# A change to a kernel

A Trainium2 kernel in Tile for eight cores. Each change is traced through the code before it is run; then its result is given, and at the end why.

## The inputs

From the reference program:

~~~python
kernel_name = 'mk_xattn_seq_d1_seqx_r2_6139e0'
~~~

The reference program's inputs, by name, type and shape, before any split over the cores:

~~~text
x: bfloat16 [4, 1024, 512]
ctx_1024: bfloat16 [4, 1024, 512]
L0_xattn_qkv_w: bfloat16 [1536, 512]
L0_xattn_sa_out_w: bfloat16 [512, 512]
L0_xattn_sa_out_b: bfloat16 [512]
L0_xattn_r_w1: bfloat16 [128, 512]
L0_xattn_r_b1: bfloat16 [128]
L0_xattn_r_w2: bfloat16 [1, 128]
L0_xattn_r_b2: bfloat16 [1]
L0_xattn_ca_in_w: bfloat16 [1536, 512]
L0_xattn_ca_in_b: bfloat16 [1536]
L0_xattn_ca_out_w: bfloat16 [512, 512]
L0_xattn_ca_out_b: bfloat16 [512]
L0_xattn_ff_w1: bfloat16 [2048, 512]
L0_xattn_ff_b1: bfloat16 [2048]
L0_xattn_ff_w2: bfloat16 [512, 2048]
L0_xattn_ff_b2: bfloat16 [512]
L0_xattn_n1_g: bfloat16 [512]
L0_xattn_n1_b: bfloat16 [512]
L0_xattn_n2_g: bfloat16 [512]
L0_xattn_n2_b: bfloat16 [512]
L0_xattn_n3_g: bfloat16 [512]
L0_xattn_n3_b: bfloat16 [512]
~~~

## The kernel

This version passes the check below.

~~~python
from contextlib import ExitStack
import concourse.bass as bass
import concourse.tile as tile
from concourse import mybir
from concourse.kernels.custom_comms.mesh import tile_mesh_allgather_device
F32 = mybir.dt.float32
BF = mybir.dt.bfloat16
ACTF = mybir.ActivationFunctionType
ALU = mybir.AluOpType
ENG = mybir.EngineType
EPS = 1e-5
P = "L0_xattn_"
def input_shard_spec():
    return {"ctx_1024": (("core_a", "core_b"), None, None)}
PACK2 = [("r_b1", 1), ("r_w2", 1), ("n2_g", 4), ("n2_b", 4), ("n3_g", 4), ("n3_b", 4), ("ca_in_b", 12),
         ("ff_b1", 16)]
COL = 0.513e-3
def step(pe=0.0, post=(), deps=(), sets=None, mm=0, sc=0, pts=0, free=False):
    return dict(pe=pe, post=post, deps=deps, sets=sets, mm=mm, sc=sc, pts=pts, free=free)
class Sched:
    PTS = 9
    def __init__(self, t0):
        self.eng = {k: t0 for k in "TADP"}
        self.done = {}
        self.mm = [t0, t0]
        self.sc = [t0, t0, t0]
        self.live = 0
        self.tasks = []
    def add(self, gen, prio):
        self.tasks.append([gen, prio, next(gen), 0.0])
    def start(self, task):
        d = task[2]
        if any(k not in self.done for k in d["deps"]) or (d["pts"] and self.live + d["pts"] > self.PTS):
            return None
        r = max([self.done[k] for k in d["deps"]] + [0.0 if d["free"] else task[3]]) + 0.15
        if d["mm"]:
            r = max(r, self.mm[-2] + 0.1)
        if d["sc"]:
            r = max(r, self.sc[-3] + 0.1, self.sc[-2] - 0.2 if d["sc"] == 2 else 0.0)
        if d["pe"]:
            return max(r, self.eng["T"])
        return max([r] + [self.eng[c[0][0]] for c in d["post"] if c[0][0] != "*"])
    def emit(self, task, t):
        d = task[2]
        end = t + d["pe"]
        if d["pe"]:
            self.eng["T"] = end
        choice = 0
        fin = end
        rel = end
        for chain in d["post"]:
            u = end + 0.1
            for k, (e, dur) in enumerate(chain):
                if e == "*":
                    fd, fa = max(u, self.eng["D"]) + dur[0], max(u, self.eng["A"]) + dur[1]
                    choice = 0 if fd <= fa else 1
                    e, u = ("D", fd) if choice == 0 else ("A", fa)
                else:
                    u = max(u, self.eng[e]) + dur
                self.eng[e] = u
                if d["sc"] == 2 and e == "A":
                    self.sc += [u - dur / 2, u]
                if k == 0:
                    rel = max(rel, u)
                u += 0.1
            fin = max(fin, u)
        if d["mm"]:
            self.mm.append(rel)
        if d["sc"] == 1:
            self.sc.append(rel)
        self.live += d["pts"]
        task[3] = fin
        if d["sets"] is not None:
            self.done[d["sets"]] = fin
        try:
            task[2] = task[0].send(choice)
        except StopIteration:
            self.tasks.remove(task)
    def run(self):
        while self.tasks:
            now = self.eng["T"]
            best = None
            for task in self.tasks:
                t = self.start(task)
                if t is None:
                    continue
                key = (max(t, now + 0.05), task[1])
                if best is None or key < best[0]:
                    best = (key, task, t)
            assert best is not None, "schedule is stuck"
            self.emit(best[1], best[2])
def kernel(tc, ins, outs):
    nc = tc.nc
    out = outs[0]
    x = ins["x"]
    ctx = ins["ctx_1024"]
    W = {k[len(P):]: v for k, v in ins.items() if k.startswith(P)}
    pid = nc.partition_id()
    bidx = pid // 2
    h = pid % 2
    with ExitStack() as es:
        cp = es.enter_context(tc.tile_pool(name="cp", bufs=1))
        wk = es.enter_context(tc.tile_pool(name="wk", bufs=3))
        scp = es.enter_context(tc.tile_pool(name="scp", bufs=3, space=bass.MemoryType.PSUM))
        mmp = es.enter_context(tc.tile_pool(name="mmp", bufs=2, space=bass.MemoryType.PSUM))
        def sc_tile(dt=F32):
            return scp.tile([128, 1024 if dt == F32 else 2048], dt, tag="sc", name="sc")
        def mm_tile(dt=F32):
            return mmp.tile([128, 512 if dt == F32 else 1024], dt, tag="mm", name="mm")
        es.enter_context(tc.manual_schedule(engines={ENG.PE, ENG.Activation, ENG.SP, ENG.DVE, ENG.Pool}))
        xall = wk.tile([128, 4, 2, 512], BF, name="xall", tag="big8", bufs=2)
        xv = x.rearrange("b (s j p) d -> b j p s d", j=2, p=128)
        clk = [2.2]
        F = Sched(1.0)
        def arrive(key, us):
            clk[0] += us + 0.2
            F.done[key] = clk[0] + 1.8
        def load_x(s0, s1):
            for s in range(s0, s1):
                arrive(("x", s), 0.75)
            for j, hh in ((0, h), (1, 1 - h)):
                nc.sync.dma_start(out=xall[:, s0:s1, j, :],
                                  in_=xv[bass.ds(bidx, 1), bass.ds(hh, 1)][0, 0][:, s0:s1, :])
        def wT(name, rows, r0=0, tname=None):
            src = W[name]
            t = cp.tile([128, src.shape[1] // 128, rows], BF, name=tname or name)
            nc.sync.dma_start_transpose(out=t[:], in_=src[r0:r0 + rows, :])
            arrive(tname or name, 1.8 * rows * src.shape[1] / (512 * 512))
            return t
        def load_rows(eng, names, tname):
            t = cp.tile([64, 128], BF, name=tname)
            o = 0
            for name, n in names:
                src = W[name] if name != "r_w2" else W[name][0]
                eng.dma_start(out=t[o:o + n, :], in_=src.rearrange("(c p) -> c p", p=128))
                col[name] = (o, n)
                o += n
            return t, o
        load_x(0, 1)
        col = {}
        o = 0
        for name, n in PACK2:
            col[name] = (o, n)
            o += n
        pro1, np1 = load_rows(nc.scalar, [("n1_g", 4), ("n1_b", 4)], "pro1")
        def brow(name, lo, n):
            t = cp.tile([128, n], BF, name=name + "_b%d" % lo)
            nc.gpsimd.dma_start(out=t[:], in_=W[name][lo:lo + n].partition_broadcast(128))
            return t
        pro2, np2 = load_rows(nc.scalar, PACK2, "pro2")
        rb2b = cp.tile([128, 1], BF, name="rb2b")
        nc.scalar.dma_start(out=rb2b[:], in_=W["r_b2"][0:1].partition_broadcast(128))
        F.done["par2"] = 11.0
        wkT = wT("qkv_w", 512, 512, "wkT")
        wqT = wT("qkv_w", 512, 0, "wqT")
        load_x(1, 2)
        wvT = wT("qkv_w", 512, 1024, "wvT")
        x0 = wk.tile([128, 8, 512], BF, name="x0", tag="big8", bufs=2)
        x0v = x[0].rearrange("(t p) d -> p t d", p=128)
        for q in range(2):
            nc.sync.dma_start(out=x0[:, 4 * q:4 * q + 4, :], in_=x0v[:, 4 * q:4 * q + 4, :])
            arrive(("x0", q), 1.6)
        load_x(2, 4)
        rw1T = wT("r_w1", 128)
        ctxT = cp.tile([128, 4, 1024], BF, name="ctxT")
        nc.sync.dma_start_transpose(out=ctxT[:], in_=ctx[0])
        arrive("ctx", 3.6)
        cvT = wT("ca_in_w", 512, 1024, "cvT")
        soT = wT("sa_out_w", 512)
        coT = wT("ca_out_w", 512)
        ckT = wT("ca_in_w", 512, 512, "ckT")
        cqT = wT("ca_in_w", 512, 0, "cqT")
        f1T = wT("ff_w1", 2048)
        f2T = wT("ff_w2", 512)
        ones = cp.tile([128, 512], BF, name="ones")
        nc.vector.memset(ones[:], 1.0)
        mhalf = cp.tile([128, 8], F32, name="mhalf")
        nc.vector.memset(mhalf[:], -0.5)
        hc = cp.tile([128, 2], F32, name="hc")
        nc.vector.memset(hc[:, 0:1], 0.0)
        nc.vector.memset(hc[:, 1:2], 1.0)
        ident = cp.tile([128, 128], BF, name="ident")
        nc.gpsimd.affine_select(out=ident[:], in_=ones[:, 0:128], pattern=[[1, 128]], compare_op=ALU.is_equal,
                                fill=0.0, base=0, channel_multiplier=-1)
        msk = cp.tile([128, 2, 128], BF, name="msk")
        nc.gpsimd.affine_select(out=msk[:, 0, :], in_=ones[:, 0:128], pattern=[[1, 128]], compare_op=ALU.is_ge,
                                fill=0.0, base=0, channel_multiplier=-1)
        ii = cp.tile([128, 4], F32, name="ii")
        nc.gpsimd.iota(ii[:], pattern=[[256, 4]], base=1, channel_multiplier=1, allow_small_or_imprecise_dtypes=True)
        hcol = cp.tile([128, 1], F32, name="hcol")
        nc.vector.tensor_copy(out=hcol[:], in_=hc[:, bass.ds(h, 1)])
        nc.vector.tensor_scalar(out=msk[:, 1, :], in0=ones[:, 0:128], scalar1=hcol[:], scalar2=None, op0=ALU.mult)
        rowinv = cp.tile([128, 4], F32, name="rowinv")
        nc.vector.scalar_tensor_tensor(out=rowinv[:], in0=hcol[:].to_broadcast([128, 4]), scalar=128.0, in1=ii[:],
                                       op0=ALU.mult, op1=ALU.add)
        nc.vector.reciprocal(out=rowinv[:], in_=rowinv[:])
        warm = sc_tile()
        for i in range(18):
            nc.tensor.matmul(warm[:, 0:512], lhsT=ones[:, 0:128], rhs=ones[:], start=True, stop=True)
        par = cp.tile([128, 64], F32, name="par")
        def params(pro, n, o):
            pp = mm_tile(BF)
            nc.tensor.transpose(pp[:, 0:n], pro[0:n, :], ident[0:n, 0:n])
            nc.vector.tensor_copy(out=par[:, o:o + n], in_=pp[:, 0:n])
        def pc(name, base=8):
            return par[:, base + col[name][0]:base + col[name][0] + col[name][1]]
        g1, b1n, rb1, rw2 = pc("n1_g", 0), pc("n1_b", 0), pc("r_b1"), pc("r_w2")
        g2, b2n, g3, b3n = pc("n2_g"), pc("n2_b"), pc("n3_g"), pc("n3_b")
        cibf, fb1 = pc("ca_in_b"), pc("ff_b1")
        def ln_stats(srcs, name):
            n = len(srcs)
            st = wk.tile([128, n, 6], F32, name="st" + name, tag="st%d" % n)
            mv = wk.tile([128, n, 2], F32, name="mv" + name, tag="mv%d" % n)
            for i, s in enumerate(srcs):
                nc.vector.bn_stats(out=st[:, i, :], in_=s)
            for i in range(n):
                nc.vector.bn_aggr(out=mv[:, i, :], in_=st[:, i, :])
            ve = wk.tile([128, n], F32, name="ve" + name, tag="ve%d" % n)
            nc.vector.tensor_scalar(out=ve[:], in0=mv[:, :, 1], scalar1=EPS, scalar2=None, op0=ALU.add)
            rs = wk.tile([128, n], F32, name="rs" + name, tag="rs%d" % n)
            nc.gpsimd.tensor_tensor(out=rs[:], in0=ve[:], in1=mhalf[:, 0:n], op=ALU.pow)
            return mv, rs
        def normalize(dst, src, mv, rs, i):
            nc.vector.tensor_scalar(out=dst, in0=src, scalar1=mv[:, i, 0:1], scalar2=rs[:, i:i + 1],
                                    op0=ALU.subtract, op1=ALU.mult)
        KT = cp.tile([128, 4, 8, 128], BF, name="KT")
        QT = cp.tile([128, 4, 4, 128], BF, name="QT")
        Va = cp.tile([128, 8, 16, 33], BF, name="Va")
        VM = cp.tile([128, 8, 528], BF, name="VM")
        KcT = cp.tile([128, 4, 1024], BF, name="KcT")
        QcT = cp.tile([128, 4, 4, 128], BF, name="QcT")
        Vc = cp.tile([128, 8, 16, 33], BF, name="Vc")
        res = cp.tile([128, 4, 512], F32, name="res")
        denall = cp.tile([128, 2, 4, 16], F32, name="denall")
        nc.gpsimd.memset(Va[:, :, :, 32:33], 1.0)
        def evac(eng, dst, src):
            if eng == 0:
                nc.vector.tensor_copy(out=dst, in_=src)
            else:
                nc.scalar.copy(out=dst, in_=src)
        xns = {}
        def g_ln1(s):
            yield step(post=[[("D", 1.6), ("P", 0.67)]], deps=[("x", s)])
            mv, rs = ln_stats([xall[:, s, j, :] for j in range(2)], "l1%d" % s)
            yield step(post=[[("D", 0.65)]], sets=("xn", s))
            if s % 2 == 0:
                xns[s // 2] = wk.tile([128, 2, 2, 512], BF, name="xn", tag="w4", bufs=2)
            xn = xns[s // 2]
            for j in range(2):
                normalize(xn[:, s % 2, j, :], xall[:, s, j, :], mv, rs, j)
        rst = {}
        def g_rstats():
            st = cp.tile([128, 4, 6], F32, name="rst")
            mv0 = cp.tile([128, 8, 2], F32, name="mv0")
            sq = cp.tile([128, 2, 4], F32, name="rsq")
            for i in range(4):
                yield step(post=[[("A", 1.25)]], deps=[("x0", 0)], sets=("rsA", i))
                junk = wk.tile([128, 512], BF, name="junk", tag="a1", bufs=5)
                nc.scalar.activation(out=junk[:], in_=x0[:, i, :], func=ACTF.Copy, accum_out=sq[:, 0, i:i + 1])
                junk2 = wk.tile([128, 512], BF, name="junk", tag="a1", bufs=5)
                nc.scalar.activation(out=junk2[:], in_=x0[:, i, :], func=ACTF.Square, accum_out=sq[:, 1, i:i + 1])
                yield step(post=[[("D", 0.75)]], deps=[("x0", 1)], free=True, sets=("rsD", i))
                nc.vector.bn_stats(out=st[:, i, :], in_=x0[:, 4 + i, :])
                nc.vector.bn_aggr(out=mv0[:, 4 + i, :], in_=st[:, i, :])
            yield step(post=[[("D", 0.9), ("P", 1.65)]], deps=[("rsA", 3)])
            nc.vector.tensor_scalar(out=sq[:], in0=sq[:], scalar1=1.0 / 512, scalar2=None, op0=ALU.mult)
            nc.vector.tensor_copy(out=mv0[:, 0:4, 0], in_=sq[:, 0, :])
            m2 = cp.tile([128, 4], F32, name="m2")
            nc.vector.tensor_tensor(out=m2[:], in0=sq[:, 0, :], in1=sq[:, 0, :], op=ALU.mult)
            nc.vector.tensor_tensor(out=mv0[:, 0:4, 1], in0=sq[:, 1, :], in1=m2[:], op=ALU.subtract)
            ve = cp.tile([128, 8], F32, name="ve0")
            nc.vector.tensor_scalar(out=ve[:], in0=mv0[:, :, 1], scalar1=EPS, scalar2=None, op0=ALU.add)
            rs0 = cp.tile([128, 8], F32, name="rs0")
            nc.gpsimd.tensor_tensor(out=rs0[:], in0=ve[:], in1=mhalf[:], op=ALU.pow)
            rst["mv"], rst["rs"] = mv0, rs0
        def g_proj(s):
            yield step(pe=0.6, post=[[("D", 0.64)], [("A", 0.9)]], deps=[("xn", s), "par1"], mm=1, sets=("xT", s))
            xn = xns[s // 2][:, s % 2]
            xT = wk.tile([128, 4, 2, 128], BF, name="xT", tag="xT", bufs=2)
            pt = mm_tile(BF)
            for dc in range(4):
                for j in range(2):
                    nc.tensor.transpose(pt[:, (dc * 2 + j) * 128:(dc * 2 + j + 1) * 128],
                                        xn[:, j, dc * 128:(dc + 1) * 128], ident[:])
            for dc in range(4):
                src = pt[:, dc * 256:(dc + 1) * 256].rearrange("p (a b) -> p a b", a=2)
                if dc % 2:
                    nc.scalar.activation(out=xT[:, dc], in_=src, func=ACTF.Identity, scale=g1[:, dc:dc + 1],
                                         bias=b1n[:, dc:dc + 1])
                else:
                    nc.vector.tensor_scalar(out=xT[:, dc], in0=src, scalar1=g1[:, dc:dc + 1],
                                            scalar2=b1n[:, dc:dc + 1], op0=ALU.mult, op1=ALU.add)
            xT_ = [("xT", s)]
            for op in range(2):
                e = yield step(pe=2048 * COL, post=[[("*", (0.6, 0.48))]], deps=xT_ + ["wkT"], mm=1, sets=("K", s, op),
                               free=True)
                ps = mm_tile()
                for o2 in range(2):
                    oc = 2 * op + o2
                    for dc in range(4):
                        nc.tensor.matmul(ps[:, o2 * 256:o2 * 256 + 256], lhsT=wkT[:, dc, oc * 128:(oc + 1) * 128],
                                         rhs=xT[:, dc], start=dc == 0, stop=dc == 3)
                dst = KT[:, 2 * op:2 * op + 2, 2 * s:2 * s + 2, :].rearrange("p a b c -> p a (b c)")
                evac(e, dst, ps[:, 0:512].rearrange("p (a b) -> p a b", a=2))
            e = yield step(pe=2048 * COL, post=[[("*", (0.6, 0.48))]], deps=xT_ + ["wqT"], mm=1, sets=("Q", s), free=True)
            ps = mm_tile()
            for oc in range(4):
                for dc in range(4):
                    nc.tensor.matmul(ps[:, oc * 128:oc * 128 + 128], lhsT=wqT[:, dc, oc * 128:(oc + 1) * 128],
                                     rhs=xT[:, dc, 0, :], start=dc == 0, stop=dc == 3)
            evac(e, QT[:, :, s, :], ps[:, 0:512].rearrange("p (a b) -> p a b", a=4))
            for j in range(2):
                e = yield step(pe=2048 * COL, post=[[("*", (0.6, 0.48))]], deps=xT_ + ["wvT"], mm=1, sets=("V", s, j),
                               free=True)
                pos = 2 * s + j
                ps = mm_tile()
                for dc in range(4):
                    nc.tensor.matmul(ps[:, 0:512], lhsT=xT[:, dc, j, :], rhs=wvT[:, dc, :], start=dc == 0, stop=dc == 3)
                evac(e, Va[:, pos, :, 0:32], ps[:, 0:512].rearrange("p (a b) -> p a b", a=16))
        kpos = cp.tile([128, 4, 2], F32, name="kpos")
        nkeep = cp.tile([128, 4], F32, name="nkeep")
        usc = cp.tile([128, 4], F32, name="usc")
        def hilo(src, n, name):
            t = cp.tile([128, n, 2, 16], BF, name="hl" + name)
            l = cp.tile([128, n, 16], F32, name="hll" + name)
            nc.vector.tensor_copy(out=t[:, :, 0, :], in_=src)
            nc.vector.tensor_tensor(out=l[:], in0=src, in1=t[:, :, 0, :], op=ALU.subtract)
            nc.vector.tensor_copy(out=t[:, :, 1, :], in_=l[:])
            return t
        def g_router():
            yield from g_rstats()
            yield step(pe=1.0, post=[[("D", 2.2)]], deps=["par2"], mm=1)
            mv0, rs0 = rst["mv"], rst["rs"]
            rb2 = cp.tile([128, 1], F32, name="rb2")
            nc.vector.tensor_copy(out=rb2[:], in_=rb2b[:])
            rw = cp.tile([128, 2, 8], F32, name="rw")
            nc.vector.tensor_scalar(out=rw[:, 0, :], in0=rs0[:], scalar1=1.0 / 64, scalar2=None, op0=ALU.mult)
            nc.vector.scalar_tensor_tensor(out=rw[:, 1, :], in0=rw[:, 0, :], scalar=-1.0, in1=mv0[:, :, 0],
                                           op0=ALU.mult, op1=ALU.mult)
            wts = cp.tile([128, 2, 8, 4], BF, name="wts")
            nc.vector.memset(wts[:], 0.0)
            hi = cp.tile([128, 2, 8], BF, name="hi")
            lo = cp.tile([128, 2, 8], F32, name="lo")
            nc.vector.tensor_copy(out=hi[:], in_=rw[:])
            nc.vector.tensor_tensor(out=lo[:], in0=rw[:], in1=hi[:], op=ALU.subtract)
            for b in range(2):
                pr = slice(64 * b, 64 * b + 64)
                nc.vector.tensor_copy(out=wts[pr, :, :, b], in_=hi[pr])
                nc.vector.tensor_copy(out=wts[pr, :, :, 2 + b], in_=lo[pr])
            ps = mm_tile()
            v = ps[:, 0:128].rearrange("p (c t k) -> p c t k", c=4, t=8)
            first = True
            for dc in range(4):
                for t in range(8):
                    nc.tensor.matmul(v[:, dc, t, :], lhsT=x0[:, t, dc * 128:(dc + 1) * 128], rhs=wts[:, 0, t, :],
                                     start=first, stop=False, skip_group_check=True)
                    first = False
                nc.tensor.matmul(ps[:, dc * 32:dc * 32 + 32], lhsT=ones[:, 0:128],
                                 rhs=wts[:, 1].rearrange("p a b -> p (a b)"),
                                 start=False, stop=True, skip_group_check=True)
            xb = cp.tile([128, 4, 8, 4], F32, name="xb")
            nc.vector.tensor_copy(out=xb[:].rearrange("p a b c -> p (a b c)"), in_=ps[:, 0:128])
            xbs = cp.tile([128, 4, 8, 2], F32, name="xbs")
            nc.vector.tensor_tensor(out=xbs[:], in0=xb[:, :, :, 0:2], in1=xb[:, :, :, 2:4], op=ALU.add)
            xbf = xbs[:].rearrange("p a b c -> p a (b c)")
            nc.vector.tensor_tensor(out=xbf, in0=xbf, in1=g1.unsqueeze(2).to_broadcast([128, 4, 16]), op=ALU.mult)
            nc.vector.tensor_tensor(out=xbf, in0=xbf, in1=b1n.unsqueeze(2).to_broadcast([128, 4, 16]), op=ALU.add)
            xbh = hilo(xbf, 4, "x")
            yield step(pe=0.6, post=[[("D", 1.4)]], deps=["r_w1"], mm=1)
            ps = mm_tile()
            for oc in range(4):
                for dc in range(4):
                    nc.tensor.matmul(ps[:, oc * 32:oc * 32 + 32], lhsT=wkT[:, dc, oc * 128:(oc + 1) * 128],
                                     rhs=xbh[:, dc, :, :], start=dc == 0, stop=dc == 3)
            brs = cp.tile([128, 4, 2, 16], F32, name="brs")
            nc.vector.tensor_copy(out=brs[:].rearrange("p a b c -> p (a b c)"), in_=ps[:, 0:128])
            br = cp.tile([128, 4, 16], F32, name="br")
            nc.vector.tensor_tensor(out=br[:], in0=brs[:, :, 0, :], in1=brs[:, :, 1, :], op=ALU.add)
            brh = hilo(br[:], 4, "b")
            yield step(pe=0.6, post=[[("D", 1.4)]], deps=["r_w1"], mm=1)
            ps = mm_tile()
            for oc in range(4):
                nc.tensor.matmul(ps[:, 0:32], lhsT=rw1T[:, oc, :], rhs=brh[:, oc, :, :], start=oc == 0, stop=oc == 3)
            hds = cp.tile([128, 32], F32, name="hds")
            nc.vector.tensor_copy(out=hds[:], in_=ps[:, 0:32])
            hd = cp.tile([128, 1, 16], F32, name="hd")
            nc.vector.tensor_tensor(out=hd[:, 0, :], in0=hds[:, 0:16], in1=hds[:, 16:32], op=ALU.add)
            nc.vector.tensor_scalar(out=hd[:, 0, :], in0=hd[:, 0, :], scalar1=rb1, scalar2=0.0, op0=ALU.add, op1=ALU.max)
            nc.vector.tensor_scalar(out=hd[:, 0, :], in0=hd[:, 0, :], scalar1=rw2, scalar2=None, op0=ALU.mult)
            hdh = hilo(hd[:], 1, "h")
            yield step(pe=0.6, post=[[("D", 3.0)]], mm=1, sets="keep")
            ps = mm_tile()
            nc.tensor.matmul(ps[:, 0:32], lhsT=ones[:, 0:128], rhs=hdh[:, 0, :, :], start=True, stop=True)
            rsb = cp.tile([128, 32], F32, name="rsb")
            nc.vector.tensor_copy(out=rsb[:], in_=ps[:, 0:32])
            rr = cp.tile([128, 16], F32, name="rr")
            nc.vector.scalar_tensor_tensor(out=rr[:], in0=rsb[:, 0:16], scalar=rb2[:], in1=rsb[:, 16:32],
                                           op0=ALU.add, op1=ALU.add)
            nc.vector.tensor_scalar(out=rr[:], in0=rr[:], scalar1=0.0, scalar2=None, op0=ALU.is_gt)
            kt = cp.tile([128, 4, 2], F32, name="kt")
            for b in range(2):
                pr = slice(64 * b, 64 * b + 64)
                nc.vector.tensor_copy(out=kt[pr].rearrange("p a b -> p (a b)"),
                                      in_=rr[pr, :].rearrange("p (t b) -> p t b", b=2)[:, :, b])
            kd = cp.tile([128, 4], F32, name="kd")
            nc.vector.tensor_tensor(out=kd[:], in0=kt[:, :, 1], in1=kt[:, :, 0], op=ALU.subtract)
            nc.vector.tensor_scalar(out=kd[:], in0=kd[:], scalar1=hcol[:], scalar2=None, op0=ALU.mult)
            nc.vector.tensor_tensor(out=kpos[:, :, 0], in0=kt[:, :, 0], in1=kd[:], op=ALU.add)
            nc.vector.tensor_tensor(out=kpos[:, :, 1], in0=kt[:, :, 1], in1=kd[:], op=ALU.subtract)
            nc.vector.tensor_scalar(out=nkeep[:], in0=kpos[:, :, 0], scalar1=-1.0, scalar2=1.0, op0=ALU.mult, op1=ALU.add)
            nc.vector.tensor_tensor(out=usc[:], in0=nkeep[:], in1=rowinv[:], op=ALU.mult)
        VS = cp.tile([128, 3, 16, 32], BF, name="VS")
        VMh = {}
        def mask_V(s):
            for j in range(2):
                pos = 2 * s + j
                nc.vector.tensor_scalar(out=VM[:, pos, :], in0=Va[:, pos].rearrange("p a b -> p (a b)"),
                                        scalar1=kpos[:, s, j:j + 1], scalar2=None, op0=ALU.mult)
            t = wk.tile([128, 528], BF, name="VMh", tag="VMh", bufs=2)
            nc.vector.tensor_scalar(out=t[:], in0=VM[:, 2 * s + 1, :], scalar1=hcol[:], scalar2=None, op0=ALU.mult)
            VMh[s] = t
            nc.gpsimd.tensor_tensor(out=res[:, s, :], in0=xall[:, s, 0, :], in1=sob[:], op=ALU.add)
            if s < 3:
                nc.gpsimd.tensor_tensor(out=VS[:, s], in0=Va[:, 2 * s, :, 0:32], in1=Va[:, 2 * s + 1, :, 0:32], op=ALU.add)
                if s:
                    nc.gpsimd.tensor_tensor(out=VS[:, s], in0=VS[:, s], in1=VS[:, s - 1], op=ALU.add)
        def g_U(s):
            yield step(post=[[("D", 0.85)], [("P", 3.4)]], deps=["keep", ("V", s, 0), ("V", s, 1)], sets=("M", s))
            mask_V(s)
            yield step(pe=1536 * COL, post=[[("D", 0.66)]], mm=1, sets=("U", s))
            ps = mm_tile()
            nc.tensor.matmul(ps[:], lhsT=msk[:, 0, :], rhs=Va[:, 2 * s, :, 0:32], start=True, stop=False)
            if s:
                nc.tensor.matmul(ps[:], lhsT=ones[:, 0:128], rhs=VS[:, s - 1], start=False, stop=False)
            nc.tensor.matmul(ps[:], lhsT=msk[:, 1, :], rhs=Va[:, 2 * s + 1, :, 0:32], start=False, stop=True)
            U = wk.tile([128, 512], BF, name="U", tag="U", bufs=2)
            U_t[s] = U
            nc.vector.tensor_scalar(out=U[:], in0=ps[:], scalar1=usc[:, s:s + 1], scalar2=None, op0=ALU.mult)
        def g_crossK(oc):
            for half in range(2):
                e = yield step(pe=2048 * COL, post=[[("*", (0.66, 0.57))]], deps=["ctx", "ckT", "par2"], mm=1,
                               sets=("Kc", oc, half), free=True)
                ps = mm_tile()
                for dc in range(4):
                    nc.tensor.matmul(ps[:], lhsT=ckT[:, dc, oc * 128:(oc + 1) * 128],
                                     rhs=ctxT[:, dc, 512 * half:512 * half + 512], start=dc == 0, stop=dc == 3)
                dst, bk = KcT[:, oc, 512 * half:512 * half + 512], cibf[:, 4 + oc:5 + oc]
                if e:
                    nc.scalar.activation(out=dst, in_=ps[:], func=ACTF.Identity, bias=bk)
                else:
                    nc.vector.tensor_scalar(out=dst, in0=ps[:], scalar1=bk, scalar2=None, op0=ALU.add)
        cobv = cp.tile([128, 512], F32, name="cobv")
        def g_crossV():
            for k in range(8):
                e = yield step(pe=2048 * COL, post=[[("*", (0.6, 0.48))]], deps=["ctx", "cvT", "vone"], mm=1, sets=("Vc", k),
                               free=True)
                ps = mm_tile()
                for dc in range(4):
                    nc.tensor.matmul(ps[:], lhsT=ctxT[:, dc, k * 128:(k + 1) * 128], rhs=cvT[:, dc, :],
                                     start=dc == 0, stop=dc == 3)
                evac(e, Vc[:, k, :, 0:32], ps[:].rearrange("p (a b) -> p a b", a=16))
        def g_cobv():
            yield step(post=[[("D", 0.6)]], deps=["par2"])
            bvc = cp.tile([128, 4, 128], BF, name="bvc")
            nc.vector.tensor_copy(out=bvc[:], in_=cibf[:, 8:12].unsqueeze(2).to_broadcast([128, 4, 128]))
            yield step(pe=2048 * COL, post=[[("D", 0.6)]], deps=["ca_out_w"], mm=1, sets="cobv")
            ps = mm_tile()
            for t in range(4):
                nc.tensor.matmul(ps[:], lhsT=bvc[:, t, :], rhs=coT[:, t, :], start=t == 0, stop=t == 3)
            nc.vector.tensor_tensor(out=cobv[:], in0=ps[:], in1=cob[:], op=ALU.add)
        def batch(phase, s, t, poss):
            tiles = [sc_tile(), sc_tile()]
            dbl = phase == 0 and s == 0
            n = 4 if dbl else len(poss)
            for tt in range(2 if dbl else 1):
                for jj, pos in enumerate(poss):
                    for i in range(4):
                        pr = slice(32 * i, 32 * i + 32)
                        lhsT = KT[pr, t + tt, pos, :] if phase == 0 else KcT[pr, t, pos * 128:(pos + 1) * 128]
                        q = (QT if phase == 0 else QcT)[pr, t + tt, s, :]
                        o = (i % 2) * 512 + (2 * tt + jj) * 128
                        nc.tensor.matmul(tiles[i // 2][:, o:o + 128], lhsT=lhsT, rhs=q, start=True, stop=True,
                                         tile_position=(32 * i, 0), skip_group_check=True)
            sc = 512.0 ** -0.5 if phase == 0 else 32.0 ** -0.5
            pts = []
            for i in range(2):
                pt = wk.tile([128, 2, 4, 128], BF, name="pt", tag="pt", bufs=9)
                nc.scalar.activation(out=pt[:, :, 0:n, :].rearrange("p a b c -> p a (b c)"),
                                     in_=tiles[i][:].rearrange("p (a b) -> p a b", a=2)[:, :, 0:n * 128],
                                     func=ACTF.Exp, scale=sc)
                if phase == 0 and poss[-1] == 2 * s + 1:
                    for k in (0, 2) if dbl else (n - 2,):
                        w = pt[:, :, k, :]
                        nc.gpsimd.affine_select(out=w, in_=w, pattern=[[0, 2], [1, 128]], compare_op=ALU.is_ge,
                                                fill=0.0, base=0, channel_multiplier=-1)
                pts.append(pt)
            return poss, pts
        attn_t = {}
        U_t = {}
        def pv(phase, s, t, batches):
            off = 2 * (t % 2) if phase == 0 and s == 0 else 0
            accT = mm_tile()
            acc = accT[:, 0:132].rearrange("p (b c) -> p b c", b=4)
            first = True
            n = sum(len(b[0]) for b in batches)
            for i in range(4):
                k = 0
                for poss, pts in batches:
                    for jj, pos in enumerate(poss):
                        hd_ = 4 * t + i
                        if phase:
                            rhs = Vc[:, pos, hd_, :]
                        elif pos == 2 * s + 1:
                            rhs = VMh[s][:, hd_ * 33:hd_ * 33 + 33]
                        else:
                            rhs = VM[:, pos, hd_ * 33:hd_ * 33 + 33]
                        k += 1
                        nc.tensor.matmul(acc[:, i, :], lhsT=pts[i // 2][:, i % 2, jj + off, :], rhs=rhs,
                                         start=first, stop=k == n, skip_group_check=True)
                        first = False
            if (phase, s) not in attn_t:
                attn_t[phase, s] = wk.tile([128, 512], BF, name="attn", tag="a1", bufs=5)
            attn = attn_t[phase, s]
            den = denall[:, phase, s, 4 * t:4 * t + 4]
            rec = wk.tile([128, 4], F32, name="rec", tag="rec")
            av = attn[:, 128 * t:128 * t + 128].rearrange("p (a b) -> p a b", a=4)
            rb = rec[:].unsqueeze(2).to_broadcast([128, 4, 32])
            if phase == 0:
                nc.vector.tensor_scalar(out=den, in0=acc[:, :, 32], scalar1=nkeep[:, s:s + 1], scalar2=None, op0=ALU.add)
                nc.vector.reciprocal(out=rec[:], in_=den)
                nc.vector.tensor_scalar(out=rec[:], in0=rec[:], scalar1=kpos[:, s, 0:1], scalar2=None, op0=ALU.mult)
                tmp = wk.tile([128, 4, 32], F32, name="tmpa", tag="tmpa")
                nc.vector.tensor_tensor(out=tmp[:], in0=acc[:, :, 0:32], in1=rb, op=ALU.mult)
                nc.gpsimd.tensor_tensor(out=av, in0=tmp[:],
                                        in1=U_t[s][:, 128 * t:128 * t + 128].rearrange("p (a b) -> p a b", a=4), op=ALU.add)
            else:
                nc.vector.tensor_copy(out=den, in_=acc[:, :, 32])
                nc.vector.reciprocal(out=rec[:], in_=den)
                nc.vector.tensor_tensor(out=av, in0=acc[:, :, 0:32], in1=rb, op=ALU.mult)
        def transp4(src, eng, g=None, b=None):
            pt = mm_tile(BF)
            for dc in range(4):
                nc.tensor.transpose(pt[:, dc * 128:dc * 128 + 128], src[:, dc * 128:dc * 128 + 128], ident[:])
            o = wk.tile([128, 4, 128], BF, name="tr", tag="tr", bufs=3)
            if g is None:
                evac(eng, o[:].rearrange("p a b -> p (a b)"), pt[:, 0:512])
            else:
                for dc in range(4):
                    if eng:
                        nc.scalar.activation(out=o[:, dc, :], in_=pt[:, dc * 128:dc * 128 + 128], func=ACTF.Identity,
                                             scale=g[:, dc:dc + 1], bias=b[:, dc:dc + 1])
                    else:
                        nc.vector.tensor_scalar(out=o[:, dc, :], in0=pt[:, dc * 128:dc * 128 + 128],
                                                scalar1=g[:, dc:dc + 1], scalar2=b[:, dc:dc + 1], op0=ALU.mult,
                                                op1=ALU.add)
            return o
        def proj_res(phase, s, aT, w):
            ps = mm_tile()
            for t in range(4):
                nc.tensor.matmul(ps[:], lhsT=aT[:, t, :], rhs=w[:, t, :], start=t == 0, stop=t == 3)
            nc.vector.tensor_tensor(out=res[:, s, :], in0=ps[:], in1=res[:, s, :], op=ALU.add)
        def ln_a(s, name):
            return ln_stats([res[:, s, :]], name)
        def ln_b(s, mvrs, bias):
            y = wk.tile([128, 512], BF, name="y", tag="a1", bufs=5)
            normalize(y[:], res[:, s, :], mvrs[0], mvrs[1], 0)
            nc.gpsimd.tensor_tensor(out=res[:, s, :], in0=res[:, s, :], in1=bias[:], op=ALU.add)
            return y
        def g_head(phase, s, w, bias, g, b):
            e = yield step(pe=0.3, post=[[("*", (0.33, 0.48))]], deps=[("att", phase, s)], mm=1)
            aT = transp4(attn_t[phase, s], e)
            yield step(pe=2048 * COL, post=[[("D", 1.75), ("P", 0.55)]], mm=1,
                       deps=["sa_out_w" if phase == 0 else "ca_out_w"])
            proj_res(phase, s, aT, w)
            mvrs = ln_a(s, "l%d" % (2 + phase))
            yield step(post=[[("D", 0.46)], [("P", 1.1)]], deps=["cobv"])
            y = ln_b(s, mvrs, bias)
            e = yield step(pe=0.3, post=[[("*", (1.0, 0.9))]], mm=1)
            return transp4(y, e, g, b)
        def g_chain0(s):
            yT = yield from g_head(0, s, soT, cobv, g2, b2n)
            yield step(pe=2048 * COL, post=[[("D", 0.6)]], mm=1, sets=("Qc", s), deps=["cqT"])
            ps = mm_tile()
            for oc in range(4):
                for dc in range(4):
                    nc.tensor.matmul(ps[:, oc * 128:oc * 128 + 128], lhsT=cqT[:, dc, oc * 128:(oc + 1) * 128],
                                     rhs=yT[:, dc, :], start=dc == 0, stop=dc == 3)
            nc.vector.tensor_tensor(out=QcT[:, :, s, :], in0=ps[:].rearrange("p (a b) -> p a b", a=4),
                                    in1=cibf[:, 0:4].unsqueeze(2).to_broadcast([128, 4, 128]), op=ALU.add)
        ov = out.rearrange("b (s j p) d -> b s p j d", j=2, p=128)
        def g_chain1(s, last):
            yT = yield from g_head(1, s, coT, fb2, g3, b3n)
            hT = None
            hsets = []
            for fq in range(4):
                both = last
                post = [[("D", 0.55)], [("A", 0.55)]] if both else [[("*", (1.03, 1.0))]]
                e = yield step(pe=2048 * COL, post=post, mm=1, deps=["ff_w1"] + ([("yT", s)] if fq else []), free=fq > 0,
                               sets=("h", s, fq))
                if fq == 0:
                    F.done["yT", s] = 0.0
                    hT = wk.tile([128, 16, 128], BF, name="hT", tag="w4", bufs=2)
                ps = mm_tile()
                for f in range(4):
                    fc = 4 * fq + f
                    for dc in range(4):
                        nc.tensor.matmul(ps[:, f * 128:f * 128 + 128], lhsT=f1T[:, dc, fc * 128:(fc + 1) * 128],
                                         rhs=yT[:, dc, :], start=dc == 0, stop=dc == 3)
                for f in range(4):
                    fc = 4 * fq + f
                    if (both and f % 2) or (not both and e):
                        nc.scalar.activation(out=hT[:, fc, :], in_=ps[:, f * 128:f * 128 + 128], func=ACTF.Relu,
                                             bias=fb1[:, fc:fc + 1])
                    else:
                        nc.vector.tensor_scalar(out=hT[:, fc, :], in0=ps[:, f * 128:f * 128 + 128],
                                                scalar1=fb1[:, fc:fc + 1], scalar2=0.0, op0=ALU.add, op1=ALU.max)
                hsets.append(("h", s, fq))
            for lo, hi in ((0, 8), (8, 16)) if not last else ((0, 16),):
                yield step(pe=(hi - lo) * 512 * COL, post=[[("D", 0.6)]], mm=1, deps=hsets + ["ff_w2"])
                ps = mm_tile()
                for fc in range(lo, hi):
                    nc.tensor.matmul(ps[:], lhsT=hT[:, fc, :], rhs=f2T[:, fc, :], start=fc == lo, stop=fc == hi - 1)
                if hi < 16:
                    nc.vector.tensor_tensor(out=res[:, s, :], in0=ps[:], in1=res[:, s, :], op=ALU.add)
            ofin = wk.tile([128, 512], BF, name="ofin", tag="a1", bufs=5)
            nc.vector.tensor_tensor(out=ofin[:], in0=ps[:], in1=res[:, s, :], op=ALU.add)
            every = wk.tile([128, 8, 512], BF, name="every", tag="big8", bufs=2)
            tile_mesh_allgather_device(tc, every[:], ofin[:], "R p f -> S p R f", replica_groups=[list(range(8))])
            for b in range(4):
                nc.sync.dma_start(out=ov[b, s], in_=every[:, 2 * b:2 * b + 2, :])
        groups = [(ph, s, t) for ph in range(2) for s in range(4) for t in range(4)]
        bmap = {}
        def chunks_of(phase, s):
            poss = list(range(2 * s + 2)) if phase == 0 else list(range(8))
            return [poss[i:i + 4] for i in range(0, len(poss), 4)]
        def g_scores():
            for phase, s, t in groups:
                if phase == 0 and s == 0 and t % 2:
                    bmap[phase, s, t] = bmap[phase, s, t - 1]
                    F.done["E", phase, s, t] = F.done["E", phase, s, t - 1]
                    continue
                bmap[phase, s, t] = []
                ch = chunks_of(phase, s)
                for ci, poss in enumerate(ch):
                    if phase == 0:
                        deps = [("K", s, 0), ("K", s, 1), ("Q", s)] if t % 2 == 0 or s else []
                    else:
                        deps = [("Qc", s), ("Kc", t, 0), ("Kc", t, 1)]
                    n = 4 if s == 0 and phase == 0 else len(poss)
                    diag = phase == 0 and ci == len(ch) - 1
                    exp = 2 * (0.05 + n * 0.214)
                    post = [[("A", exp), ("P", 1.45 if s == 0 else 0.75)]] if diag else [[("A", exp)]]
                    yield step(pe=0.22 + 0.066 * n, post=post, deps=deps, sc=2, pts=2, free=True,
                               sets=("E", phase, s, t) if ci == len(ch) - 1 else None)
                    bmap[phase, s, t].append(batch(phase, s, t, poss))
        def g_pv():
            for phase, s, t in groups:
                n = sum(len(c) for c in chunks_of(phase, s))
                deps = [("E", phase, s, t)] + ([("M", s), ("U", s)] if phase == 0 else [("Vc", k) for k in range(8)])
                post = [[("D", 0.85)] + ([("P", 0.4)] if phase == 0 else [])]
                yield step(pe=4 * n * 0.0255 + 0.05, post=post, deps=deps, mm=1, free=True, sets=("pv", phase, s, t))
                pv(phase, s, t, bmap[phase, s, t])
                if not (phase == 0 and s == 0 and t % 2 == 0):
                    F.live -= 2 * len(bmap[phase, s, t])
                if t == 3:
                    F.done["att", phase, s] = max(F.done.get(("pv", phase, s, k), 0.0) for k in range(4))
                    F.add(g_chain0(s) if phase == 0 else g_chain1(s, s == 3), 2 + 0.1 * s if phase == 0 else 4 + 0.1 * s)
        def g_late():
            yield step(post=[[("P", 0.57)]], deps=[("M", 0)], sets="vone")
            nc.gpsimd.memset(Vc[:, :, :, 32:33], 1.0)
        def g_par1():
            yield step(pe=0.1, post=[[("D", 0.1)]], deps=[("x", 0)], mm=1, sets="par1")
            params(pro1, np1, 0)
        def g_par2():
            yield step(pe=0.1, post=[[("D", 0.12)]], deps=[("xT", 0)], mm=1, sets="par2")
            params(pro2, np2, 8)
        del F.done["par2"]
        F.eng["T"] = 6.0
        F.add(g_par1(), 0.5)
        F.add(g_par2(), 2)
        F.add(g_pv(), 0)
        F.add(g_scores(), 1)
        for s in range(4):
            F.add(g_ln1(s), 1.5 + 0.1 * s)
            F.add(g_proj(s), 5 + s)
            F.add(g_U(s), 3 + 0.1 * s)
        F.add(g_router(), 3.5)
        F.add(g_late(), 9)
        F.add(g_cobv(), 9)
        F.add(g_crossV(), 10)
        for oc in range(4):
            F.add(g_crossK(oc), 11 + oc)
        sob = brow("sa_out_b", 0, 512)
        cob = brow("ca_out_b", 0, 512)
        fb2 = brow("ff_b2", 0, 512)
        F.run()
~~~

## The check

Each version is built for the chip and then run in the instruction-level simulator with its race detector on. The run must end, and the outputs must be finite and agree with the reference within bounds. A version can fail by a data race, a semaphore race, a deadlock, NaN or inf, wrong values, a read of memory that it has not written, or a refusal by the build. The simulator fills memory that was never written with NaN and refuses most reads of bytes that still belong to an earlier tile. Tile gives a tile its slot at its first write; tiles of one tag take their slots in the order in which the code first writes them, while other ready work may be reordered; a deadlock over slots is found when the kernel is built. The race detector takes semaphore waits and drains, with what follows from them, as order. Queue order serves between TensorE's matmuls and transposes, except in the row-tile case below; on another engine it does not order a compute instruction's write after an earlier compute instruction's read, whatever the distance. It also counts as data races, when nothing orders them, two engines on one PSUM bank and 32-partition quadrant, reads included; two matmuls from different row tiles of one tiling mode into one bank and quadrant; and two Pool instructions in which different Q7 cores both read or both write the same 16 partitions, the cores being counted from each operand's start partition. A wait on an engine's compute instruction covers its earlier compute instructions. Most reads of SBUF or PSUM bytes last written under another tensor's name are refused, padding included.

## Change 1, to the kernel above

~~~diff
--- before.py
+++ after.py
@@ -26,6 +26,8 @@
         self.sc = [t0, t0, t0]
         self.live = 0
         self.tasks = []
+        self.busy = 0.0
+        self.log = []
     def add(self, gen, prio):
         self.tasks.append([gen, prio, next(gen), 0.0])
     def start(self, task):
@@ -43,6 +45,9 @@
     def emit(self, task, t):
         d = task[2]
         end = t + d["pe"]
+        self.busy += d["pe"]
+        if t > self.eng["T"] + 0.3 and d["pe"]:
+            self.log.append((round(self.eng["T"], 1), round(t - self.eng["T"], 2), d["sets"], d["deps"][:2]))
         if d["pe"]:
             self.eng["T"] = end
         choice = 0
@@ -84,7 +89,7 @@
                 t = self.start(task)
                 if t is None:
                     continue
-                key = (max(t, now + 0.05), task[1])
+                key = (max(t, now + 0.3) if task[2]["pe"] else max(t - 1.2, now + 0.3), task[1])
                 if best is None or key < best[0]:
                     best = (key, task, t)
             assert best is not None, "schedule is stuck"
@@ -274,7 +279,9 @@
             nc.gpsimd.tensor_tensor(out=rs0[:], in0=ve[:], in1=mhalf[:], op=ALU.pow)
             rst["mv"], rst["rs"] = mv0, rs0
         def g_proj(s):
-            yield step(pe=0.6, post=[[("D", 0.64)], [("A", 0.9)]], deps=[("xn", s), "par1"], mm=1, sets=("xT", s))
+            yield step(pe=0.6, post=[[("D", 0.64)], [("A", 0.9)]], mm=1, sets=("xT", s),
+                       deps=[("xn", s), "par1"] + ([("K", s - 2, 0), ("K", s - 2, 1), ("Q", s - 2), ("V", s - 2, 0),
+                                                    ("V", s - 2, 1)] if s > 1 else []))
             xn = xns[s // 2][:, s % 2]
             xT = wk.tile([128, 4, 2, 128], BF, name="xT", tag="xT", bufs=2)
             pt = mm_tile(BF)
@@ -425,7 +432,8 @@
                 if s:
                     nc.gpsimd.tensor_tensor(out=VS[:, s], in0=VS[:, s], in1=VS[:, s - 1], op=ALU.add)
         def g_U(s):
-            yield step(post=[[("D", 0.85)], [("P", 3.4)]], deps=["keep", ("V", s, 0), ("V", s, 1)], sets=("M", s))
+            yield step(post=[[("D", 0.85)], [("P", 3.4)]], sets=("M", s),
+                       deps=["keep", ("V", s, 0), ("V", s, 1)] + ([("pv", 0, s - 2, 3)] if s > 1 else []))
             mask_V(s)
             yield step(pe=1536 * COL, post=[[("D", 0.66)]], mm=1, sets=("U", s))
             ps = mm_tile()
@@ -567,7 +575,9 @@
             nc.gpsimd.tensor_tensor(out=res[:, s, :], in0=res[:, s, :], in1=bias[:], op=ALU.add)
             return y
         def g_head(phase, s, w, bias, g, b):
-            e = yield step(pe=0.3, post=[[("*", (0.33, 0.48))]], deps=[("att", phase, s)], mm=1)
+            prev = [] if s == 0 else [("Qc", s - 1)] if phase == 0 else [("h", s - 1, 3)]
+            e = yield step(pe=0.3, post=[[("*", (0.33, 0.48))]], deps=[("att", phase, s)] + prev, mm=1,
+                           sets=("aT", phase, s))
             aT = transp4(attn_t[phase, s], e)
             yield step(pe=2048 * COL, post=[[("D", 1.75), ("P", 0.55)]], mm=1,
                        deps=["sa_out_w" if phase == 0 else "ca_out_w"])
@@ -575,7 +585,7 @@
             mvrs = ln_a(s, "l%d" % (2 + phase))
             yield step(post=[[("D", 0.46)], [("P", 1.1)]], deps=["cobv"])
             y = ln_b(s, mvrs, bias)
-            e = yield step(pe=0.3, post=[[("*", (1.0, 0.9))]], mm=1)
+            e = yield step(pe=0.3, post=[[("*", (1.0, 0.9))]], mm=1, sets=("yt", phase, s))
             return transp4(y, e, g, b)
         def g_chain0(s):
             yT = yield from g_head(0, s, soT, cobv, g2, b2n)
@@ -595,7 +605,7 @@
             for fq in range(4):
                 both = last
                 post = [[("D", 0.55)], [("A", 0.55)]] if both else [[("*", (1.03, 1.0))]]
-                e = yield step(pe=2048 * COL, post=post, mm=1, deps=["ff_w1"] + ([("yT", s)] if fq else []), free=fq > 0,
+                e = yield step(pe=2048 * COL, post=post, mm=1, deps=["ff_w1"] + ([("yT", s)] if fq else [("ff", s - 2)] if s > 1 else []), free=fq > 0,
                                sets=("h", s, fq))
                 if fq == 0:
                     F.done["yT", s] = 0.0
@@ -616,7 +626,8 @@
                                                 scalar1=fb1[:, fc:fc + 1], scalar2=0.0, op0=ALU.add, op1=ALU.max)
                 hsets.append(("h", s, fq))
             for lo, hi in ((0, 8), (8, 16)) if not last else ((0, 16),):
-                yield step(pe=(hi - lo) * 512 * COL, post=[[("D", 0.6)]], mm=1, deps=hsets + ["ff_w2"])
+                yield step(pe=(hi - lo) * 512 * COL, post=[[("D", 0.6)]], mm=1, deps=hsets + ["ff_w2"],
+                           sets=("ff", s) if hi == 16 else None)
                 ps = mm_tile()
                 for fc in range(lo, hi):
                     nc.tensor.matmul(ps[:], lhsT=hT[:, fc, :], rhs=f2T[:, fc, :], start=fc == lo, stop=fc == hi - 1)
@@ -657,6 +668,9 @@
             for phase, s, t in groups:
                 n = sum(len(c) for c in chunks_of(phase, s))
                 deps = [("E", phase, s, t)] + ([("M", s), ("U", s)] if phase == 0 else [("Vc", k) for k in range(8)])
+                if t == 0 and 4 * phase + s > 1:
+                    k = 4 * phase + s - 2
+                    deps.append(("yt", k // 4, k % 4))
                 post = [[("D", 0.85)] + ([("P", 0.4)] if phase == 0 else [])]
                 yield step(pe=4 * n * 0.0255 + 0.05, post=post, deps=deps, mm=1, free=True, sets=("pv", phase, s, t))
                 pv(phase, s, t, bmap[phase, s, t])
@@ -694,3 +708,6 @@
         cob = brow("ca_out_b", 0, 512)
         fb2 = brow("ff_b2", 0, 512)
         F.run()
+        print('PRED', F.eng, F.busy)
+        for l in F.log:
+            print('PRED', l)
~~~

### Trace

1. The diff, in order.
   - `__init__` and `emit` gain `busy` and `log`, Python values only.
   - `run` changes the key: PE steps get a floor of `now + 0.3`, and steps without PE use `max(t - 1.2, now + 0.3)`. This can reorder the emission of every step.
   - `g_proj(s)` for s = 2, 3 also waits for K, Q and V of s-2 (tag `xT`, bufs=2).
   - `g_U(s)` for s = 2, 3 waits for `("pv", 0, s - 2, 3)` (tag `VMh`, bufs=2).
   - `g_head` gains `prev` and two `sets` (tags `tr`, `a1`).
   - `g_chain1` fq=0 waits for `("ff", s - 2)`, and the last FF step sets `("ff", s)` (tag `w4`).
   - `g_pv` at t=0 waits for `yt` of two groups before (tag `a1`, bufs=5).
   - Prints are added after `F.run()`.
   No device instruction, operand, shape or pool is new.

2. Python validity. `d["deps"][:2]` is applied to lists or to the default tuple, both of which slice. `round` gets floats. The nested conditional `[("yT", s)] if fq else [("ff", s - 2)] if s > 1 else []` parses as intended: fq>0 takes yT, and fq=0 takes ff only for s of 2 or 3. `k = 4 * phase + s - 2` inside `g_pv` is local to that generator, and the later `for k in range(4)` generator expression has its own scope. This closes.

3. Can the new dependencies hit `assert best is not None`? Each key must have a setter that does not wait on its waiter.
   - xT(2) needs V(0,1), and xT(3) needs V(1,1). Those come from earlier `g_proj` tasks.
   - M(2) needs pv(0,0,3), which needs M(0), U(0) and E(0,0,3). E for an odd t is copied when the generator resumes, after `self.done[d["sets"]] = fin`, so it exists.
   - pv(0,2,0) has k=0 and needs yt(0,0). chain0(0) was added at pv(0,0,3), and its `cobv` needs only par2 and ca_out_w.
   - pv(1,0,0) has k=2 and needs yt(0,2), whose head needs Qc(1).
   - pv(1,1,0) needs yt(0,3), pv(1,2,0) needs yt(1,0), and pv(1,3,0) needs yt(1,1), whose head needs `("h", 0, 3)`.
   - chain1(2) fq=0 needs ff(0). The pair `(8, 16)` gives `hi == 16`, so it is set. chain1(3) needs ff(1), likewise.
   The graph always points to earlier groups.

4. Does the pt budget close a cycle with these waits? Live may reach 8 of 9, since each batch adds 2. A group takes at most 4 (two chunks), scores are issued in the order that pv consumes them, and pv subtracts after each group. If pv waits on yt, that chain uses no pt. In s=0, the odd t subtracts the shared 2. No cycle results.

5. Does the -1.2 place an instruction before its producer? `start` still returns None while any dep is absent from `done`, and a task's steps stay sequential, so only the choice among eligible steps changes. Implicit orders not expressed in deps need a check.
   - `xns[s // 2]` is created by even s. ln1(2) and ln1(3) have arrivals about 16.5 and 17.4 and priorities 1.7 and 1.8. Step 1 of s=2 is eligible no later and wins ties; its fin is earlier, so its second step also precedes that of s=3. `xns[1]` exists.
   - The `mv2` and `rs2` tags have three slots: could stats(3) be emitted before normalize(0)? x0 arrives near 5 and x3 near 17.4, so normalize(0) has a far smaller t.

6. `VS[:, s - 1]` read by `mask_V(s)`: could M(1) come before M(0)? Both need `keep`, and the router's input x0 (second half) arrives near 15.5. V(0,*) and V(1,*) both wait for wvT near 11.9, and task proj(0) has the lower priority number. Even if keep came first, V(0) is emitted first. With equal t, priority 3 beats 3.1. M(2) needs pv(0,0,3), which comes later; when it is ready, M(1) is no later in t and wins a tie. M(3) needs pv(0,1,3), later than pv(0,0,3). The order 0, 1, 2, 3 holds, and U(s) follows M(s) in its own task.

7. Slots: a deadlock needs a tile's first write emitted before the last access of the tile it replaces.
   - `xT`: xT(2) follows all five projection steps of s=0, and xT(3) all of s=1.
   - `VMh`: the third tile follows pv(0,0,3), the last reader of `VMh[0]`.
   - `w4`: xn0, xn1, hT0, hT1, hT2, hT3. hT0 and hT1 come after every projection, because pv(1,0) needs all earlier phases. hT2 follows ff(0), and hT3 follows ff(1). The final FF matmuls are emitted as that step resumes, before another choice.
   - `big8`: every(0) follows M(3) and the router, the last users of xall and x0. Each later `every` is written and drained in one step.

8. Tag `a1`, five slots: attn, y, ofin and the early junk. Junk ends before `keep`, hence before any attn. attn(k) follows yt(k-2), when attn(k-2) and y(k-2) have been read. Worst case around attn of (1,2): y(1,1), attn(1,3), ofin(0) and ofin(1) can be written before its transpose. That is four tiles, leaving the fifth allocation, y(1,2), after its release. For attn(1,3): y(1,2), ofin(0), ofin(1) and ofin(2) are four again. Even strict rotation holds.

9. Tag `tr`, three slots. Within a phase, head s+1 starts after Qc(s) or h(s,3), the last reader of yT(s). Across phases, a possible series is yT(0,2), aT(1,0), yT(1,0), aT(0,3). The fourth replaces yT(0,2), and `prev` demands Qc(2) first. Then yT(0,3) replaces aT(1,0), which was read before yT(1,0) was written. aT(1,1) then follows h(0,3). For these tiles it closes. Tags `st1`, `mv1` and `rs1` see at most two open heads, against three slots.

10. PSUM: `mm` tiles are taken and drained inside one step, and the `sc` tiles of the scores within `batch`. No step is split, so every drain is emitted before the next step's tile. Row-tile outputs keep `o = (i % 2) * 512` in separate banks, and reuse of an sc slot waits on the Exp reads, whatever order the steps take. The Trainium skill warns of row tiles and of two engines on one bank; here the separate banks within a batch and the waits that Tile generates, within a tile and at its release, cover both.

11. Other data that moved: cobv is awaited in ln_b, Vc ones through `vone`, parameters through par1 and par2, and all weight DMAs are emitted before `F.run()`. res(s) runs M(s), proj_res(0), ln_b, Qc(s), E(1,s), proj_res(1), as before. The scheduler takes no device data, so all eight cores emit the collectives in the same order. The body of the allgather helper is not printed; its calls are unchanged.

12. Forecast: no missing producer, slot cycle or stuck dependency was found, and the added deps express real slot limits. The riskiest reuse is the `a1` ring once the key has shifted; it is closed by `deps.append(("yt", k // 4, k % 4))` together with `prev`. A pass is expected.

Verdict before the run: it passes the check (chance of passing: 90 in 100).

### Result

The version passed the check.

## Why change 1 passed

A near version deadlocked:

~~~text
concourse.bass_interp.DeadlockException: Deadlock detected!
Tile VMh_850 (needed by I-851, InstTensorScalarPtr from kernel.py::420) is waiting for a slot of tag 'VMh' (without tag= or offset=, a tile's tag is its name) of pool 'wk' (bufs=2); all of that tag's slots are held by VMh_773, VMh_809.
Tile mm_911 (needed by I-912, InstMatmult from kernel.py::518) is waiting for a slot of tag 'mm' (without tag= or offset=, a tile's tag is its name) of pool 'mmp' (bufs=2); all of that tag's slots are held by mm_855, mm_871.
If the tiles on a line above must be live at the same time, raise bufs= for their tag or give some of them another tag.
[cut]
~~~

From that version to this one (the hunks that bear on the fault; 9 others are left out):

~~~diff
--- before.py
+++ after.py
@@ -426,5 +433,6 @@
                     nc.gpsimd.tensor_tensor(out=VS[:, s], in0=VS[:, s], in1=VS[:, s - 1], op=ALU.add)
         def g_U(s):
-            yield step(post=[[("D", 0.85)], [("P", 3.4)]], deps=["keep", ("V", s, 0), ("V", s, 1)], sets=("M", s))
+            yield step(post=[[("D", 0.85)], [("P", 3.4)]], sets=("M", s),
+                       deps=["keep", ("V", s, 0), ("V", s, 1)] + ([("pv", 0, s - 2, 3)] if s > 1 else []))
             mask_V(s)
             yield step(pe=1536 * COL, post=[[("D", 0.66)]], mm=1, sets=("U", s))
~~~

`tc.manual_schedule(` covers PE, Activation, SP, DVE and Pool, so, reading the code, each engine follows the order that `Sched` emits. A tile whose first write is emitted before the last read of the tile it replaces can therefore close a slot cycle: it does so when that read also waits, directly or through other engines, on work queued behind the write.

The break that the message names first is `VMh`, with `bufs=2`. `mask_V(s)` writes it on DVE, and the phase 0 `pv` matmuls of the same s read it. The hunk printed above does not show the key, but the near version likely has the new `max(t - 1.2, now + 0.3)` already. That key favours steps without PE, which include the mask step.

There, `VMh_850` (by order the third, s = 2) waited with `VMh_773` and `VMh_809` holding both slots. Behind it, `mm_911`, likely a `pv` accumulator, waited on `mm_855` and `mm_871`. Likely the DVE work that would free those sat behind I-851, while the matmuls that read the first `VMh` sat behind I-912.

`[("pv", 0, s - 2, 3)] if s > 1` emits M(2) only after the last reader of `VMh[0]`. The kernel before the change had no such edge; its key `max(t, now + 0.05)` gave steps without PE no 1.2 head start, and its order happened to fit.

The other edges bound `xT`, `tr`, `w4` and `a1` in the same way. Every edge points to earlier work, so the scheduler never sticks.

On a chip. No chip run of this version is shown, and a pass in the simulator leaves that open.

The trace in hindsight. The forecast was right. Step 7 decided it: the third `VMh` tile follows pv(0,0,3), the last reader of the first. Steps 3 and 4 show that the new edges cannot stick the scheduler. The arrivals 11.9, 15.5, about 16.5 and 17.4 recount, as do the five projection steps and the four later `a1` tiles. Step 12 ranks the `a1` ring as riskiest; the near run's printed lines name `VMh` and `mm`, and its message is cut. Step 11 leaves the allgather helper's body unread. The pass settles the orders that steps 5 and 6 argued from estimated times, for this schedule only.

To carry over. When a host-side scheduler's sort key changes under a manual schedule, check each rotating tag for an explicit edge from the last reader of the old tile to the first writer of the tile that takes its slot. Then check that every such edge points to earlier work.
